# A change to a kernel

A Trainium2 kernel in raw Bass. Each change is traced through the code before it is run; then its result is given, and at the end why.

## The inputs

From the reference program:

~~~python
kernel_name = 'mk_flamingo_gated_d1_seqx_r8_191c3a'
~~~

The reference program's inputs, by name, type and shape:

~~~text
x: float32 [64, 128, 128]
ctx_1024: float32 [64, 77, 128]
g_xattn: float32 [1]
g_ffn: float32 [1]
L0_xattn_wq: float32 [128, 128]
L0_xattn_wk: float32 [128, 128]
L0_xattn_wv: float32 [128, 128]
L0_ffn_Wr: float32 [128, 8]
L0_ffn_br: float32 [8]
L0_ffn_W1: float32 [8, 128, 256]
L0_ffn_b1: float32 [8, 256]
L0_ffn_W2: float32 [8, 256, 128]
L0_ffn_b2: float32 [8, 128]
~~~

## The kernel

This version passes the check below. Parts that the changes do not touch are left out, as marked.

~~~python
from contextlib import ExitStack
import concourse.bass as bass
from concourse import mybir
ALU = mybir.AluOpType
ACT = mybir.ActivationFunctionType
AXIS_X = mybir.AxisListType.X
F32 = mybir.dt.float32
BF16 = mybir.dt.bfloat16
U32 = mybir.dt.uint32
I32 = mybir.dt.int32
EPS = 1e-5
CHUNKS = (8, 12, 12, 12, 12)
DENSE = 8
MAX_LAG = 8
SCORE_LAG = 13
OUT_LAG = 14
# ... lines 17 to 21 left out
def flamingo_kernel(nc, x, ctx_t, g_xattn, g_ffn, w_att_t, w_router, b_router, w1, b1, w2, b2, out):
    B, S, D = x.shape
    NG, _, KEYS4 = ctx_t.shape
    NB = B // NG
    KEYS = KEYS4 // NB
    HEADS, DEPTH = 16, D // 16
    PER = 4
    HG = HEADS // PER
    ROWS = 128 // PER
    E = w_router.shape[1]
    HID = w1.shape[1] // E
    HC = HID // 128
    VW = DEPTH + 1
    WIDE = NB * S
    SCALE = 1.0 / float(DEPTH) ** 0.5
    assert S == 128 and D == 128 and NB == 4 and E == 8
# ... lines 38 to 43 left out
    NMAX, TMAX = max(CHUNKS), max(TILES)
    SB, G0 = sum(CHUNKS), sum(CHUNKS) // NB
    assert SB + DENSE == B and all(n % NB == 0 for n in CHUNKS) and DENSE == 2 * NB
    CHUNK_OF = [c for c, n in enumerate(CHUNKS + (DENSE,)) for _ in range(n)]
    SEQ0.append(SB)
    CHUNK_OF_QUAD = [c for c in range(NC) for _ in range(QUADS[c])]
    LAST_ATT = B + OUT_LAG
# ... lines 51 to 53 left out
    SCATTER_AT, QUAD_AT, ADD_AT = [], [], []
    t = 0
    while len(ADD_AT) < SB:
        late = t >= LAST_ATT
        for _ in range(4 if late else 2):
            last = QUAD0[CHUNK_OF[len(ADD_AT)]] + QUADS[CHUNK_OF[len(ADD_AT)]] - 1 if len(ADD_AT) < SB else NQ
            if len(SCATTER_AT) < SB and PLACED[CHUNK_OF[len(SCATTER_AT)]] < t:
                SCATTER_AT.append(t)
            elif len(QUAD_AT) > last and QUAD_AT[last] + 3 <= t:
                ADD_AT.append(t)
        if len(QUAD_AT) < NQ and t not in RANKED:
            c = CHUNK_OF_QUAD[len(QUAD_AT)]
            whole = SEQ0[c] + CHUNKS[c]
            if len(SCATTER_AT) >= whole and SCATTER_AT[whole - 1] + (2 if late else 4) <= t:
                QUAD_AT.append(t)
        t += 1
    GATHERED = [ADD_AT[b // NB * NB + NB - 1] for b in range(SB)]
# ... lines 71 to 77 stand in the diff
        def sb(name, shape, dt=F32):
            return stack.enter_context(nc.sbuf_tensor(name, shape, dt))
        def sem(name):
            return stack.enter_context(nc.semaphore(name))
        ident = sb("ident", [128, 128])
        ident_b = sb("ident_b", [128, 128], BF16)
        w_att = sb("w_att", [128, 3 * D])
        wq_sb, wk_sb, wv_sb = w_att[:, 0:D], w_att[:, D:2 * D], w_att[:, 2 * D:3 * D]
        w1_sb = sb("w1_sb", [128, E * HID])
        w1_lo = sb("w1_lo", [128, E * HID], BF16)
        w2_sb = sb("w2_sb", [128, E * HC * D])
        wr_sb = sb("wr_sb", [128, E])
        br_sb = sb("br_sb", [128, E])
        b1_cols = sb("b1_cols", [128, E * HC])
# ... lines 92 to 96 left out
        zeros_b = sb("zeros_b", [128, WIDE], BF16)
        ones_k = sb("ones_k", [2 * PER, HG * KEYS4], BF16)
# ... lines 99 to 105 left out
        xs_all = sb("xs_all", [128, B, D])
        ctx_in = [sb(f"ctx_in{i}", [128, KEYS4]) for i in range(2)]
# ... lines 108 to 111 left out
        xn1 = sb("xn1", [128, NB, D])
        xT1 = sb("xT1", [128, WIDE])
        q_hl = [sb(f"q_hl{i}", [128, 2, WIDE], BF16) for i in range(2)]
        k_hl = [sb(f"k_hl{i}", [128, 2, KEYS4], BF16) for i in range(2)]
# ... lines 116 to 124 stand in the diff
        o_norm = sb("o_norm", [128, HEADS, DEPTH])
        stats2 = sb("stats2", [128, 6])
        mv2 = [sb(f"mv2_{i}", [128, NB, 2]) for i in range(2)]
        ve2 = [sb(f"ve2_{i}", [128, NB]) for i in range(2)]
        rstd2 = [sb(f"rstd2_{i}", [128, NB]) for i in range(2)]
        xn2 = sb("xn2", [128, NB, D])
        xT2 = sb("xT2", [128, WIDE])
        rows = [sb(f"rows{i}", [128, NMAX, 2 * D], BF16) for i in range(2)]
# ... lines 133 to 145 left out
        gate_all = sb("gate_all", [128, DENSE, E])
# ... lines 147 to 160 left out
        hidden = sb("hidden", [128, 4, 2, HC, 128])
        ys = [sb(f"ys{i}", [128, 4, D]) for i in range(2)]
        back = [sb(f"back{k}", [128, 16, D]) for k in range(2)]
        dense_rows = q_hl
        dense_hidden = [q_st[i][:].rearrange("p h n -> p (h n)").bitcast(F32).rearrange("p (m n) -> p m n", m=HC)
# ... lines 166 to 176 stand in the diff
        score_bank = [bank("scores0"), bank("scores1")]
        oT_bank = bank("bank_oT")
        o_bank = bank("o")
        group_bank = bank("group")
        hidden_bank = bank("hidden_p")
        y_bank = bank("y")
        router_out = slice(PER * KEYS, PER * KEYS + NB * E)
        def per(name, n):
            return [sem(f"{name}{i}") for i in range(n)]
        s_wa, s_gin, s_w = sem("attention_weights_loaded"), sem("gates_loaded"), sem("expert_weights_loaded")
        s_bias = sem("biases_loaded")
        s_b1c = sem("b1_columns_loaded")
        s_const = sem("constant_planes_stored")
        s_zeros, s_ones = sem("zeros_made"), sem("ones_of_k_made")
        s_dhi, s_dlo, s_drelu, s_dsum = (sem("dense_" + n) for n in ("rows_hi", "rows_lo", "hidden_made", "output_added"))
        s_gall = sem("gates_of_all_experts_step")
        p_dhid, p_dy = sem("pe_dense_hidden"), sem("pe_dense_y")
        s_x = per("x_loaded", NG)
        s_ctx = per("ctx_loaded", 2)
        s_qw, s_kw, s_nw = per("q_stored", 2), per("k_stored", 2), per("max_stored", 2)
        s_qst, s_kst, s_nst = per("q_stacked", 3), per("k_stacked", 3), per("max_stacked", 3)
        s_clear = per("rows_of_tiles_cleared", 2)
        s_scat = per("rows_scattered", NC)
        s_xs = per("tiles_loaded", 3)
        s_yst = per("outputs_stored", 2)
# ... lines 202 to 208 stand in the diff
        s_bn2, s_mv2, s_ve2, s_rstd2, s_xn2 = (sem(n + "2_made") for n in ("stats", "mean_var", "var_eps", "rstd", "xn"))
        s_xT1, s_qhi, s_qlo, s_khi, s_klo, s_v = (sem(n + "_made") for n in ("xT1", "q_hi", "q_lo", "k_hi", "k_lo", "v"))
        s_max, s_nm, s_nmT = sem("max_made"), sem("max_halves_made"), sem("max_turned")
        s_exp, s_oT, s_rden, s_onorm, s_x1 = (sem(n + "_made") for n in ("exp", "oT", "o_rden", "o_norm", "x1"))
        s_xT2, s_rhi, s_rlo, s_logit = (sem(n + "_made") for n in ("xT2", "rows_hi", "rows_lo", "logits"))
        s_rt, s_gexp, s_place = sem("routing_step"), sem("gap_exp_made"), sem("places_of_experts_made")
        s_relu, s_ys, s_half, s_sum = sem("hidden_made"), sem("ys_made"), sem("first_output_added"), sem("second_output_added")
        p_k, p_xT1, p_q, p_v, p_nm = (sem("pe_" + n) for n in ("k", "xT1", "q", "v", "max_turned"))
        p_max, p_st, p_pv, p_oT = (sem("pe_" + n) for n in ("max_scores", "scores", "values", "o_turned"))
        p_xT2, p_rt, p_rank, p_hid, p_y = (sem("pe_" + n) for n in ("xT2", "router", "ranks", "hidden", "y"))
        CHOSEN, BOTH, GATED, ROUTE = 12, 14, 18, 33
        FILLS = 12
        SIZES = CHUNKS + (DENSE,)
        def active(s):
            return 0 <= s < B
        def group_on(g):
            return 0 <= g < NG
# ... lines 226 to 228 left out
        def quads_at(s):
            return [q for q in range(NQ) if QUAD_AT[q] == s]
        def quads_before(s):
# ... lines 232 to 237 stand in the diff
            for t in range(SLOTS):
                slot(t)
        block = stack.enter_context(nc.Block())
        @block.sync
        def _(sp):
            x_g = x.rearrange("(g i) s d -> g s i d", i=NB)
            out_g = out.rearrange("(g i) s d -> g s i d", i=NB)
            def load_x(g):
                sp.dma_start(xs_all[:, NB * g:NB * (g + 1), :], x_g[g]).then_inc(s_x[g], 16)
            def load_ctx(g):
                if g >= 2:
                    sp.wait_ge(p_v, g - 1)
                sp.dma_start(ctx_in[g % 2][:], ctx_t[g]).then_inc(s_ctx[g % 2], 16)
            def store_k(g):
                sp.wait_ge(s_klo, g + 1)
                if g >= 2:
                    sp.wait_ge(s_kst[(g - 2) % 3], 16 * PER * ((g - 2) // 3 + 1))
                for t, half in ((0, 0), (2, 0), (1, 1)):
                    sp.dma_start(k_dram[g % 2][:, t, :, :].rearrange("p h n -> h p n"), k_hl[g % 2][:, half, :]
                                 ).then_inc(s_kw[g % 2], 16)
            def stack_k(g):
                sp.wait_ge(s_kw[g % 2], 48 * (g // 2 + 1))
# ... lines 260 to 266 stand in the diff
                    r = slice(ROWS * j, ROWS * (j + 1))
                    sp.dma_start(k_st[g % 3][r, :, :, j, :], planes[r]).then_inc(s_kst[g % 3], 16)
            def store_q(g):
                sp.wait_ge(s_qlo, g + 1)
                if g >= 2:
                    sp.wait_ge(s_qst[(g - 2) % 3], 16 * ((g - 2) // 3 + 1))
                sp.dma_start(q_dram[g % 2][:, 0:2, :], q_hl[g % 2][:, 0:1, :].to_broadcast(
                    [128, 2, WIDE])).then_inc(s_qw[g % 2], 16)
                sp.dma_start(q_dram[g % 2][:, 2, :], q_hl[g % 2][:, 1, :]).then_inc(s_qw[g % 2], 16)
            def stack_q(g):
                sp.wait_ge(s_qw[g % 2], 32 * (g // 2 + 1))
                if g >= 3:
# ... lines 279 to 291 stand in the diff
                if q >= 3:
                    sp.wait_ge(p_hid, 2 * (q - 2))
                first = 512 * (q - QUAD0[c])
                for h in range(2):
                    sp.dma_start(xsT[q % 3][:, h, :], xs_dram[c % 2][first:first + 512, h * D:(h + 1) * D],
                                 transpose=True).then_inc(s_xs[q % 3], 16)
            def store_out(g):
                if g < G0:
                    sp.wait_ge(s_sum, NB * (g + 1))
                else:
                    sp.wait_ge(s_dsum, NB * E * (g - G0 + 1))
                sp.dma_start(out_g[g], xs_all[:, NB * g:NB * (g + 1), :]).then_inc(s_out, 16)
# ... lines 304 to 322 stand in the diff
                    if t == STORE_AT[g]:
                        store_out(g)
                for q in quads_at(t + 1):
                    load_tiles(q)
            load_x(0)
            sp.dma_start(w_att[:], w_att_t).then_inc(s_wa, 16)
            load_ctx(0)
            load_x(1)
            load_ctx(1)
            slots(slot)
            sp.wait_ge(s_out, 16 * NG)
        @block.tensor
        def _(pe):
            mm = nc.tensor.matmul
            def seq_cut(b, width):
                return slice((b % NB) * width, (b % NB + 1) * width)
            def project_k(g):
                pe.wait_ge(s_ctx[g % 2], 16 * (g // 2 + 1))
                if g >= 4:
                    pe.wait_ge(s_xT2, clip(g - 3, NG))
                elif g >= 1:
                    pe.wait_ge(s_v, g)
                mm(group_bank[:, 0:KEYS4], wk_sb, ctx_in[g % 2][:], start=True, stop=True).then_inc(p_k, 1)
            def turn_x1(g):
                pe.wait_ge(s_klo, g + 1)
                pe.wait_ge(s_xn1, NB * (g + 1))
                for i in range(NB):
                    last = nc.tensor.transpose(group_bank[:, i * S:(i + 1) * S], xn1[:, i, :], ident[:])
                last.then_inc(p_xT1, 1)
            def project_q(g):
                pe.wait_ge(s_xT1, g + 1)
                mm(group_bank[:], wq_sb, xT1[:], start=True, stop=True).then_inc(p_q, 1)
            def project_v(g):
                pe.wait_ge(s_qlo, g + 1)
                for i in range(NB):
                    last = mm(group_bank[0:KEYS, i * D:(i + 1) * D], ctx_in[g % 2][:, i * KEYS:(i + 1) * KEYS], wv_sb,
                              start=True, stop=True, skip_group_check=True)
                last.then_inc(p_v, 1)
            def turn_x2(g):
                pe.wait_ge(s_v, clip(g + 4, NG))
                if g + 4 > NG:
                    pe.wait_ge(s_xT2, g)
                pe.wait_ge(s_xn2, NB * (g + 1))
                for i in range(NB):
                    last = nc.tensor.transpose(group_bank[:, i * S:(i + 1) * S], xn2[:, i, :], ident[:])
                last.then_inc(p_xT2, 1)
            def max_scores(b, h):
                g = b // NB
# ... lines 371 to 394 stand in the diff
                    last = mm(score_bank[h % 2][0:KEYS, j * S:(j + 1) * S], k_st[g % 3][:, h, b % NB, j, :],
                              q_st[g % 3][:, h, seq_cut(b, S)], start=True, stop=True, skip_group_check=True)
                last.then_inc(p_st, 1)
            def values(b, h):
                g = b // NB
                if h == 0:
# ... lines 401 to 403 left out
                    else:
                        pe.wait_ge(s_ozero, 1)
                pe.wait_ge(s_exp, HG * b + h + 1)
                for j in range(PER):
                    last = mm(oT_bank[ROWS * j:ROWS * j + VW, h * S:(h + 1) * S], v_cols[g % 3][:, b % NB, h * PER + j, :],
                              probs[h][:, j * S:(j + 1) * S], start=True, stop=True, skip_group_check=True)
                last.then_inc(p_pv, 1)
# ... lines 411 to 417 stand in the diff
                    last = nc.tensor.transpose(o_bank[:, h * S:(h + 1) * S], oT[:, h * S:(h + 1) * S], ident[:])
                last.then_inc(p_oT, 1)
            def route(g, t):
                if g == 0:
                    pe.wait_ge(s_bias, 16 * 3)
                pe.wait_ge(s_max, clip(HG * (t - MAX_LAG) + 2, HG * B))
                if g:
                    pe.wait_ge(s_logit, g)
                pe.wait_ge(s_xT2, g + 1)
                for i in range(NB):
                    last = mm(max_bank[:, router_out][:, i * E:(i + 1) * E], xT2[:, i * S:(i + 1) * S], wr_sb[:],
                              start=True, stop=True, skip_group_check=True)
                last.then_inc(p_rt, 1)
            def ranks(c):
# ... lines 432 to 435 left out
                o = y_bank[:, 0:(n + 1) * E]
                mm(o, before_b[:], both[:, 0:n + 1, :].rearrange("p n e -> p (n e)"), start=True, stop=False,
                   skip_group_check=True)
                for k in range(n):
                    last = mm(o[:, (k + 1) * E:], ones_sq[:], both[:, k:k + 1, :].to_broadcast([128, n - k, E]),
# ... lines 441 to 443 left out
            def name_weights(q):
# ... lines 445 to 448 left out
                _, held[q] = nc.values_load_multi_w_load_instructions(
                    tile_w[c % 2][0:1, at_tile:at_tile + 4], engines=[mybir.EngineType.PE], min_val=0,
                    max_val=(E - 1) * HID, skip_runtime_bounds_check_because="DVE clamps the expert's number to 0..7")
            def hidden_part(q, half):
                k = 2 * q + half
                if half == 0:
                    pe.wait_ge(s_xs[q % 3], 32 * (q // 3 + 1))
# ... lines 456 to 469 stand in the diff
                        last = mm(o, w_hi[:, at_w], tiles[:, 1, cut], start=False, stop=True, skip_group_check=True)
                last.then_inc(p_hid, 1)
            def rows_out(q):
                pe.wait_ge(s_relu, 2 * q + 2)
                if q:
                    pe.wait_ge(s_ys, q)
                if ranks_before(QUAD_AT[q] + 1):
                    pe.wait_ge(s_place, ranks_before(QUAD_AT[q] + 1))
                for t in range(4):
                    w = held[q][t]
                    o = y_bank[:, t * 128:(t + 1) * 128]
                    mm(o, ones_b[:], b2_split[:, bass.ds(w, 128)], start=True, stop=False, skip_group_check=True)
                    for m in range(HC):
                        last = mm(o, hidden[:, (2 * q + t // 2) % 4, t % 2, m, :], w2_sb[:, bass.ds(w + m * 128, 128)],
                                  start=False, stop=(m == HC - 1), skip_group_check=True)
                last.then_inc(p_y, 1)
                del held[q]
            def dense_units(n):
                g, e = G0 + n // E, n % E
                if n == 0:
                    pe.wait_ge(s_exp, HG * B)
                if e == 0:
                    pe.wait_ge(s_dlo, n // E + 1)
                if n:
                    pe.wait_ge(s_drelu, HC * n)
                w_hi = upper(w1_sb[:])
                for m in range(HC):
                    cut = slice(e * HID + m * 128, e * HID + (m + 1) * 128)
                    mm(score_bank[m][:], w_hi[:, cut], dense_rows[g % 2][:, 0, :], start=True, stop=False,
                       skip_group_check=True)
                    mm(score_bank[m][:], w1_lo[:, cut], dense_rows[g % 2][:, 0, :], start=False, stop=False,
                       skip_group_check=True)
                    mm(score_bank[m][:], w_hi[:, cut], dense_rows[g % 2][:, 1, :], start=False, stop=True,
                       skip_group_check=True).then_inc(p_dhid, 1)
            def dense_out(n):
                e = n % E
                to = (oT_bank, o_bank)[n % 2]
                pe.wait_ge(s_drelu, HC * (n + 1))
                if n == 0:
# ... lines 509 to 515 stand in the diff
                    o = to[:, i * D:(i + 1) * D]
                    mm(o, ones_b[:], b2_split[:, e * HID:e * HID + D], start=True, stop=False, skip_group_check=True)
                    for m in range(HC):
                        last = mm(o, dense_hidden[n % 2][:, m, i * S:(i + 1) * S],
                                  w2_sb[:, (e * HC + m) * D:(e * HC + m + 1) * D], start=False, stop=(m == HC - 1),
                                  skip_group_check=True)
                last.then_inc(p_dy, 1)
            def slot(t):
                u, r = t // NB, t % NB
                mx, sc, ob = t - MAX_LAG, t - SCORE_LAG, t - OUT_LAG
# ... lines 526 to 532 stand in the diff
                    max_scores(mx, 0)
                if r == 0 and group_on(u - 1):
                    project_k(u - 1)
                if r == 2 and group_on(u - 1):
# ... lines 537 to 547 left out
                if r == 0 and group_on(u - 5):
# ... lines 549 to 556 left out
                if r == 1 and group_on(u - 1):
                    turn_x1(u - 1)
                if r == 3 and group_on(u - 1):
# ... lines 560 to 571 left out
                if r == 3 and group_on(u - 4):
# ... lines 573 to 578 left out
            pe.wait_ge(s_wa, 16)
            pe.wait_ge(s_ident, 2)
            slots(slot)
# ... lines 582 to 592 stand in the diff
                    act.wait_ge(p_oT, b)
                copy(oT[:], oT_bank[:]).then_inc(s_oT, 1)
            def exp_scores(b, h):
                act.wait_ge(p_st, HG * b + h + 1)
                if b:
                    act.wait_ge(p_pv, HG * (b - 1) + h + 1)
                nc.scalar.activation(probs[h][:], score_bank[h % 2][0:KEYS, :], ACT.Exp, scale=SCALE).then_inc(s_exp, 1)
            def k_high(g):
# ... lines 601 to 603 left out
                copy(k_hl[g % 2][:, 0, :], group_bank[:, 0:KEYS4]).then_inc(s_khi, 1)
            def q_high(g):
# ... lines 606 to 608 left out
                copy(q_hl[g % 2][:, 0, :], group_bank[:]).then_inc(s_qhi, 1)
            def turned_x1(g):
# ... lines 611 to 613 left out
                copy(xT1[:], group_bank[:]).then_inc(s_xT1, 1)
            def v_columns(g):
# ... lines 616 to 618 left out
                if g >= 3:
                    act.wait_ge(p_pv, HG * NB * (g - 2))
                copy(v_cols[g % 3][:, :, :, 0:DEPTH], group_bank[0:KEYS, :].rearrange(
                    "p (i h d) -> p i h d", i=NB, h=HEADS)).then_inc(s_v, 1)
            def turned_x2(g):
# ... lines 624 to 626 left out
                copy(xT2[:], group_bank[:]).then_inc(s_xT2, 1)
            def rows_high(g):
# ... lines 629 to 634 left out
                copy(rows[c % 2][:, i:i + NB, 0:D], xn2[:]).then_inc(s_rhi, 1)
            held = {}
            def name_biases(q):
# ... lines 638 to 643 left out
                _, held[q] = nc.values_load_multi_w_load_instructions(
                    tile_b[c % 2][0:1, at_tile:at_tile + 4], engines=[mybir.EngineType.Activation], min_val=0,
                    max_val=(E - 1) * HC, skip_runtime_bounds_check_because="DVE clamps the expert's number to 0..7")
            def relu(q, half):
                k = 2 * q + half
# ... lines 649 to 659 stand in the diff
                act.wait_ge(p_y, q + 1)
                if q >= 2:
                    act.wait_ge(s_yst[q % 2], 16 * (q // 2))
                copy(ys[q % 2][:].rearrange("p t d -> p (t d)"), y_bank[:]).then_inc(s_ys, 1)
# ... lines 664 to 676 left out
            def b2_part(k):
                halves = b2_split[:].rearrange("p (e t d) -> p e t d", e=E, t=2)[:, :, 0, :]
                r = slice(32 * k, 32 * k + 1)
                part = (upper(b2_rows[r, :]), upper(b2_rest[r, :]), b2_rows[r, :])[k]
                act.wait_ge(s_fill, FILLS)
                act.wait_ge(s_b2s, 2)
                copy(halves[r], part.rearrange("p (e d) -> p e d", e=E)).then_inc(s_b2s, 1)
            def dense_rows_high(g):
                act.wait_ge(s_xT2, g + 1)
                act.wait_ge(s_qw[g % 2], 32 * (NG // 2))
                copy(dense_rows[g % 2][:, 0, :], xT2[:]).then_inc(s_dhi, 1)
            def dense_relu(n):
                for m in range(HC):
                    j = (n % E) * HC + m
                    act.wait_ge(p_dhid, HC * n + m + 1)
# ... lines 692 to 694 left out
                        act.wait_ge(s_b1c, 16)
                    nc.scalar.activation(dense_hidden[n % 2][:, m, :], score_bank[m][:], ACT.Relu,
                                         bias=b1_cols[:, j:j + 1]).then_inc(s_drelu, 1)
# ... lines 698 to 704 stand in the diff
                    first = part * (t - (14, 30)[i])
                    act.dma_start(xs_dram[i][first:first + part, :].rearrange("(t p) w -> p t w", p=128),
                                  zeros_b[:, None, 0:2 * D].to_broadcast([128, TMAX // 8, 2 * D])
                                  ).then_inc(s_clear[i], 16)
                if 22 <= t < 30:
                    part = E * HID // 4
                    if t < 26:
                        act.dma_start(w1_sb[:, (t - 22) * part:(t - 21) * part], w1[:, (t - 22) * part:(t - 21) * part]
                                      ).then_inc(s_w, 16)
# ... lines 714 to 723 stand in the diff
                    store_y(q)
                for n in dense_at(t):
                    dense_relu(n)
                if active(sc):
                    exp_scores(sc, 0)
                if r == 0 and group_on(u - 1):
                    k_high(u - 1)
                if r == 2 and group_on(u - 1):
# ... lines 732 to 741 left out
                if r == 1 and group_on(u - 1):
                    turned_x1(u - 1)
                if r == 3 and group_on(u - 1):
# ... lines 745 to 749 left out
                if r == 3 and group_on(u - 4):
# ... lines 751 to 758 left out
                if t == GATED_ALL:
                    gap_exponent(NC)
            act.wait_ge(s_zeros, 1)
            for i in range(2):
                act.dma_start(k_dram[i][:, 3, :, :], zeros_b[0:ROWS, None, 0:KEYS4].to_broadcast([ROWS, HG, KEYS4])
                              ).then_inc(s_const, 16)
# ... lines 765 to 770 stand in the diff
                act.dma_start(k_dram[i][::4, 3, :, :].rearrange("p h n -> p (h n)"), ones_k[:]).then_inc(s_const, 16)
            act.dma_start(wr_sb[:], w_router).then_inc(s_bias, 16)
            act.dma_start(br_sb[:], b_router.partition_broadcast(128)).then_inc(s_bias, 16)
# ... lines 774 to 778 left out
        def _(dve):
# ... lines 780 to 827 left out
            def rows_low(g):
                c, i = place_of(NB * g)
                dve.wait_ge(s_rhi, g + 1)
                V.tensor_tensor(rows[c % 2][:, i:i + NB, D:2 * D], xn2[:], rows[c % 2][:, i:i + NB, 0:D],
                                ALU.subtract).then_inc(s_rlo, 1)
            def k_low(g):
                dve.wait_ge(s_khi, g + 1)
                V.tensor_tensor(k_hl[g % 2][:, 1, :], group_bank[:, 0:KEYS4], k_hl[g % 2][:, 0, :],
                                ALU.subtract).then_inc(s_klo, 1)
            def q_low(g):
                dve.wait_ge(s_qhi, g + 1)
                V.tensor_tensor(q_hl[g % 2][:, 1, :], group_bank[:], q_hl[g % 2][:, 0, :],
                                ALU.subtract).then_inc(s_qlo, 1)
# ... lines 841 to 856 stand in the diff
            def heads_normed(b):
                heads = o_bank[:].rearrange("p (h v) -> p h v", h=HEADS)
# ... lines 859 to 865 left out
                V.tensor_tensor(o_norm[:], heads[:, :, 0:DEPTH], o_rden[:].unsqueeze(2).to_broadcast(
# ... lines 867 to 875 left out
            def make_logits(g):
# ... lines 877 to 880 left out
                V.tensor_tensor(logits[:, i:i + NB, :], max_bank[:, router_out].rearrange("p (i e) -> p i e", i=NB),
                                br_sb[:, None, :].to_broadcast([128, NB, E]), ALU.add).then_inc(s_logit, 1)
            def choose(c, k):
# ... lines 884 to 891 left out
                V.tensor_reduce(best[k][:, 0:n], values, AXIS_X, ALU.max).then_inc(s_rt, 1)
                dve.wait_ge(s_rt, r + 1)
                V.tensor_tensor(is_best[k][:, 0:n, :], values, best[k][:, 0:n].unsqueeze(2).to_broadcast(cube),
                                ALU.is_equal).then_inc(s_rt, 1)
                dve.wait_ge(s_rt, r + 2)
                V.tensor_tensor(ranked[k][:, 0:n, :], is_best[k][:, 0:n, :],
                                countdown[:, None, :].to_broadcast(cube), ALU.mult).then_inc(s_rt, 1)
                dve.wait_ge(s_rt, r + 3)
                V.tensor_reduce(rank_no[k][:, 0:n], ranked[k][:, 0:n, :], AXIS_X, ALU.max).then_inc(s_rt, 1)
                dve.wait_ge(s_rt, r + 4)
                V.tensor_tensor(chosen[k][:, 0:n, :], ranked[k][:, 0:n, :],
                                rank_no[k][:, 0:n].unsqueeze(2).to_broadcast(cube), ALU.is_equal).then_inc(s_rt, 1)
# ... lines 904 to 929 left out
            def gates_of_all():
                first, second = (gate[k][NC % 4][:, 0:DENSE].unsqueeze(2).to_broadcast([128, DENSE, E]) for k in range(2))
                dve.wait_ge(s_rt, ROUTE * NC + CHOSEN + 4)
                V.tensor_tensor(placed[0][:, 0:DENSE, :], chosen[0][:, 0:DENSE, :], first, ALU.mult).then_inc(s_gall, 1)
                V.tensor_tensor(placed[1][:, 0:DENSE, :], chosen[1][:, 0:DENSE, :], second, ALU.mult).then_inc(s_gall, 1)
                dve.wait_ge(s_gall, 2)
                V.tensor_tensor(gate_all[:], placed[0][:, 0:DENSE, :], placed[1][:, 0:DENSE, :], ALU.add).then_inc(s_gall, 1)
# ... lines 937 to 940 left out
            def dense_add(n):
# ... lines 942 to 950 left out
                for i in range(NB):
                    to = xs_all[:, NB * g + i, :]
# ... lines 953 to 955 left out
            def count_tiles(c):
# ... lines 957 to 960 left out
                V.tensor_tensor(more_rows[:, :, 0:n], ranks[:, n, :].unsqueeze(2).to_broadcast([128, E, n]),
                                tile_rows[:, None, 0:n].to_broadcast([128, E, n]), ALU.is_gt).then_inc(s_rt, 1)
                dve.wait_ge(s_rt, r + 1)
                V.tensor_reduce(n_tiles[:], more_rows[:, :, 0:n], AXIS_X, ALU.add).then_inc(s_rt, 1)
# ... lines 965 to 968 left out
                V.tensor_reduce(tile_end[:], tile_end_parts[:], AXIS_X, ALU.add).then_inc(s_rt, 1)
# ... lines 970 to 975 left out
            def find_places(c, k):
# ... lines 977 to 981 left out
                V.tensor_reduce(at_f[k][:, 0:n], placed[k][:, 0:n, :], AXIS_X, ALU.add).then_inc(s_rt, 1)
# ... lines 983 to 987 left out
            def name_experts(c):
                T, r = TILES[c], ROUTE * c + GATED + 11
                V.tensor_tensor(past[:, 0:T, :], tile_no[:, 0:T].unsqueeze(2).to_broadcast([128, T, E]),
                                tile_end[:, None, :].to_broadcast([128, T, E]), ALU.is_ge).then_inc(s_rt, 1)
                dve.wait_ge(s_rt, r + 1)
                V.tensor_reduce(past_sum[:, 0:T], past[:, 0:T, :], AXIS_X, ALU.add).then_inc(s_rt, 1)
# ... lines 994 to 996 left out
                if c >= 2:
                    dve.wait_ge(s_relu, 2 * QUAD0[c - 1])
# ... lines 999 to 1002 left out
            def add_experts(b):
                g = b // NB
                c, i = place_of(b)
                to = xs_all[:, b, :]
# ... lines 1007 to 1013 left out
            def split_experts(part):
                half = slice(part * (E * HID // 2), (part + 1) * (E * HID // 2))
                dve.wait_ge(s_w, 16 * 8)
                V.tensor_tensor(w1_lo[:, half], w1_sb[:, half], upper(w1_sb[:])[:, half],
# ... lines 1018 to 1033 left out
            def slot(t):
                u, r = t // NB, t % NB
                mx, ob = t - MAX_LAG, t - OUT_LAG
                if r == 1 and group_on(u - 1):
                    normed1(u - 1)
                if r == 3 and group_on(u - 4):
# ... lines 1040 to 1044 left out
                if r == 0 and G0 <= u - 5 < NG:
# ... lines 1046 to 1050 left out
                if r == 0 and group_on(u - 1):
                    k_low(u - 1)
                if r == 2 and group_on(u - 1):
                    q_low(u - 1)
                if r == 0 and group_on(u - 5):
# ... lines 1056 to 1070 left out
                if active(mx):
                    head_max(mx, 3)
                if active(ob):
# ... lines 1074 to 1085 stand in the diff
                    if ROUTED[c] <= t <= PLACED[c]:
                        routing_step(c, t - ROUTED[c])
                if t == GATED_ALL:
                    choose(NC, 0)
                    choose(NC, 1)
# ... lines 1091 to 1097 stand in the diff
        def _(pool):
            G = nc.gpsimd
            def rstd1_of(g):
# ... lines 1101 to 1103 left out
                G.tensor_tensor(rstd1[g % 2][:], ve1[g % 2][:], power[:], ALU.pow).then_inc(s_rstd1, 1)
            def rstd2_of(g):
# ... lines 1106 to 1108 left out
                G.tensor_tensor(rstd2[g % 2][:], ve2[g % 2][:], power[:], ALU.pow).then_inc(s_rstd2, 1)
            def scatter(b):
# ... lines 1111 to 1119 left out
                for k in range(2):
                    G.indirect_dma_start(out=xs_dram[c % 2], out_offset=bass.IndirectOffsetOnAxis(
                        ap=at[k][c % 4][:, i:i + 1], axis=0), in_=rows[c % 2][:, i, :],
                        in_offset=None).then_inc(s_scat[c], 16)
            def gather(b):
# ... lines 1125 to 1132 left out
                for k in range(2):
                    G.indirect_dma_start(out=back[k][:, b % 16, :], out_offset=None,
# ... lines 1135 to 1137 left out
            def split_bias(of, rest, done):
                pool.wait_ge(s_bias, 16 * 3)
                G.tensor_tensor(rest, of, upper(of), ALU.subtract).then_inc(done, 1)
                pool.wait_ge(done, 1)
                G.tensor_tensor(of[64:96], rest[64:96], upper(rest[64:96]), ALU.subtract).then_inc(done, 1)
                pool.wait_ge(done, 2)
            def slot(t):
                u, r = t // NB, t % NB
                if r == 0 and group_on(u - 1):
# ... lines 1147 to 1153 stand in the diff
                        scatter(b)
                for b in range(SB):
# ... lines 1156 to 1161 stand in the diff
            for t in (ident, ident_b):
                G.affine_select(out=t[:], in_=t[:], compare_op=ALU.not_equal, fill=1.0, base=0,
                                pattern=[[-1, 128]], channel_multiplier=1).then_inc(s_ident, 1)
            G.memset(power[:], -0.5).then_inc(s_power, 1)
            G.memset(ones_b[:], 1.0).then_inc(s_fill, 1)
            G.memset(b2_split[:], 0.0).then_inc(s_fill, 1)
            G.memset(ones_sq[:], 1.0).then_inc(s_fill, 1)
            G.memset(upto_one[:], 1.0).then_inc(s_fill, 1)
            for t in v_cols:
                G.memset(t[:, :, :, DEPTH], 1.0).then_inc(s_fill, 1)
            pool.wait_ge(s_power, 1)
            pool.wait_ge(s_fill, 4)
            G.affine_select(out=before_b[:], in_=ones_sq[:], compare_op=ALU.is_gt, fill=0.0, base=0,
                            pattern=[[1, 128]], channel_multiplier=-1).then_inc(s_fill, 1)
            G.affine_select(out=upto[:], in_=upto_one[:], compare_op=ALU.is_ge, fill=0.0, base=0,
                            pattern=[[1, E], [-1, E]], channel_multiplier=0).then_inc(s_fill, 1)
            G.iota(countdown[:], pattern=[[-1, E]], base=E, channel_multiplier=0,
                   allow_small_or_imprecise_dtypes=True).then_inc(s_fill, 1)
            G.iota(tile_rows[:], pattern=[[128, NMAX]], base=0, channel_multiplier=0,
                   allow_small_or_imprecise_dtypes=True).then_inc(s_fill, 1)
            G.iota(tile_no[:], pattern=[[1, TMAX]], base=0, channel_multiplier=0,
                   allow_small_or_imprecise_dtypes=True).then_inc(s_fill, 1)
            slots(slot)
def kernel(x, ctx_1024, g_xattn, g_ffn, L0_xattn_wq, L0_xattn_wk, L0_xattn_wv, L0_ffn_Wr, L0_ffn_br,
# ... lines 1186 to 1191 left out
    B, K, D = ctx.shape
    E, _, H = np.asarray(L0_ffn_W1).shape
    group = 4
    arrays = {
        "x": x,
        "ctx_t": ctx.reshape(B // group, group, K, D).transpose(0, 3, 1, 2).reshape(B // group, D, group * K),
# ... lines 1198 to 1200 left out
        "w1": np.asarray(L0_ffn_W1).transpose(1, 0, 2).reshape(D, E * H),
        "b1": np.asarray(L0_ffn_b1).reshape(E * H // 128, 128).T,
        "w2": np.asarray(L0_ffn_W2).reshape(E * H // 128, 128, D).transpose(1, 0, 2).reshape(128, E * H // 128 * D),
        "b2": np.asarray(L0_ffn_b2).reshape(E * D),
# ... lines 1205 to 1207 left out
    aps = [nc.dram_tensor(k, v.shape, mybir.dt.from_np(v.dtype), kind="ExternalInput").ap()
           for k, v in arrays.items()]
    out = nc.dram_tensor("out", x.shape, F32, kind="ExternalOutput").ap()
# ... lines 1211 to 1213 left out
~~~

## The check

Each version is built for the chip and then run in the instruction-level simulator with its race detector on. The run must end, and the outputs must be finite and agree with the reference within bounds. A version can fail by a data race, a semaphore race, a deadlock, NaN or inf, wrong values, a read of memory that it has not written, or a refusal by the build. The simulator fills memory that was never written with NaN and refuses most reads of bytes that still belong to an earlier tile. The race detector takes semaphore waits and drains, with what follows from them, as order. Queue order serves between TensorE's matmuls and transposes, except in the row-tile case below; on another engine it does not order a compute instruction's write after an earlier compute instruction's read, whatever the distance. It also counts as data races, when nothing orders them, two engines on one PSUM bank and 32-partition quadrant, reads included; two matmuls from different row tiles of one tiling mode into one bank and quadrant; and two Pool instructions in which different Q7 cores both read or both write the same 16 partitions, the cores being counted from each operand's start partition. A wait on an engine's compute instruction covers its earlier compute instructions. Most reads of SBUF or PSUM bytes last written under another tensor's name are refused, padding included.

## Change 1, to the kernel above

~~~diff
--- before.py
+++ after.py
@@ -71,7 +71,11 @@
     SUM_AT = [GATHERED[b] + (2 if GATHERED[b] >= LAST_ATT else 4 + b % NB // 2) for b in range(SB)]
     assert SUM_AT == sorted(SUM_AT)
     GATED_ALL = B - NB + ROUTER_LAG
-    DENSE_AT = [GATED_ALL + 1 + n for n in range(DENSE // NB * E)]
+    DENSE_AT = []
+    t = GATED_ALL + 1
+    while len(DENSE_AT) < DENSE // NB * E:
+        DENSE_AT.append(t)
+        t += 2 if t < QUAD_AT[-1] else 1
     STORE_AT = [SUM_AT[NB * g + NB - 1] + 2 for g in range(G0)] + [DENSE_AT[E - 1] + 2, DENSE_AT[2 * E - 1] + 2]
     SLOTS = max(STORE_AT) + 1
     with ExitStack() as stack:
@@ -116,9 +120,9 @@
         v_cols = [sb(f"v_cols{i}", [KEYS, NB, HEADS, VW]) for i in range(3)]
         q_st = [sb(f"q_st{i}", [128, HG, WIDE], BF16) for i in range(3)]
         k_st = [sb(f"k_st{i}", [128, HG, NB, PER, KEYS], BF16) for i in range(3)]
-        neg_max = sb("neg_max", [128, PER, HG, NB])
-        nm_hl = sb("nm_hl", [128, PER, 2, HG * NB], BF16)
-        nmT = sb("nmT", [128, S], BF16)
+        neg_max = sb("neg_max", [128, 2, PER, HG, NB // 2])
+        nm_hl = sb("nm_hl", [128, PER, 2, HG * NB // 2], BF16)
+        nmT = sb("nmT", [128 // 2, S], BF16)
         probs = [sb(f"probs{h}", [KEYS, PER * S]) for h in range(HG)]
         oT = sb("oT", [128, HG * S])
         o_rden = sb("o_rden", [128, HEADS])
@@ -166,11 +170,11 @@
                         for i in range(2)]
         q_dram = [nc.dram_tensor(f"q_dram{i}", [128, 4, WIDE], BF16).ap() for i in range(2)]
         k_dram = [nc.dram_tensor(f"k_dram{i}", [ROWS, 4, HG, KEYS4], BF16).ap() for i in range(2)]
-        nm_dram = [nc.dram_tensor(f"nm_dram{i}", [128, S], BF16).ap() for i in range(2)]
+        nm_dram = [nc.dram_tensor(f"nm_dram{i}", [128 // 2, S], BF16).ap() for i in range(2)]
         xs_dram = [nc.dram_tensor(f"xs_dram{i}", [TMAX * 128, 2 * D], BF16).ap() for i in range(2)]
         ys_dram = [nc.dram_tensor(f"ys_dram{i}", [TMAX * 128, D], F32).ap() for i in range(2)]
         flat = "p a b -> p (a b)"
-        b2_rows, b2_rest = (rows[k][:].rearrange(flat).bitcast(F32)[0:96, 0:E * D] for k in range(2))
+        b2_rows, b2_rest = (back[k][:].rearrange(flat)[0:96, 0:E * D] for k in range(2))
         def bank(name):
             return stack.enter_context(nc.psum_tensor(name, [128, 512], F32))
         max_bank = bank("max_scores")
@@ -202,7 +206,7 @@
         s_back = per("outputs_gathered", NG)
         s_out = sem("result_stored")
         s_power, s_ident0, s_ident, s_fill = sem("power_filled"), sem("ident_cleared"), sem("ident_made"), sem("constants_made")
-        s_ozero, s_kzero = sem("bank_oT_cleared"), sem("k_stacks_cleared")
+        s_ozero, s_kzero0, s_kzero = sem("bank_oT_cleared"), sem("first_k_stack_cleared"), sem("k_stacks_cleared")
         s_wlo, s_b2s = sem("w1_lo_made"), sem("b2_split_step")
         s_tanh = sem("tanh_made")
         s_bn1, s_mv1, s_ve1, s_rstd1, s_xn1 = (sem(n + "1_made") for n in ("stats", "mean_var", "var_eps", "rstd", "xn"))
@@ -232,6 +236,10 @@
             return len([q for q in range(NQ) if QUAD_AT[q] < s])
         def ranks_before(s):
             return len([c for c in range(NC) if RANKED[c] < s])
+        def max_to(b, h):
+            return (max_bank, score_bank[0], score_bank[1], y_bank)[h] if b < NB else max_bank
+        def two_banks(q):
+            return QUAD_AT[q] >= GATED_ALL
         def dense_at(s):
             return [n for n in range(len(DENSE_AT)) if DENSE_AT[n] == s]
         def slots(slot):
@@ -260,7 +268,10 @@
                 if g >= 3:
                     sp.wait_ge(p_st, HG * NB * (g - 2))
                 if g < 3:
-                    sp.wait_ge(s_kzero, g + 1)
+                    if g == 0:
+                        sp.wait_ge(s_kzero0, 1)
+                    else:
+                        sp.wait_ge(s_kzero, g)
                     sp.wait_ge(s_const, 96)
                 planes = k_dram[g % 2].rearrange("p t h (i k) -> (p t) (h i) k", i=NB)
                 for j in range(PER):
@@ -279,13 +290,13 @@
                     sp.wait_ge(p_st, HG * NB * (g - 2))
                 sp.dma_start(q_st[g % 3][:], q_dram[g % 2].rearrange("(h p) t n -> (p t) h n", h=HG)
                              ).then_inc(s_qst[g % 3], 16)
-            def store_max(g):
-                sp.wait_ge(s_nmT, g + 1)
-                sp.dma_start(nm_dram[g % 2], nmT[:]).then_inc(s_nw[g % 2], 16)
-            def stack_max(g):
-                sp.wait_ge(s_nw[g % 2], 16 * (g // 2 + 1))
-                sp.dma_start(q_st[g % 3][3::16].rearrange("p h n -> p (h n)"),
-                             nm_dram[g % 2].rearrange("(a b) q -> a (b q)", a=2 * PER)).then_inc(s_nst[g % 3], 16)
+            def store_max(g, half):
+                sp.wait_ge(s_nmT, 2 * g + half + 1)
+                sp.dma_start(nm_dram[half], nmT[:]).then_inc(s_nw[half], 16)
+            def stack_max(g, half):
+                sp.wait_ge(s_nw[half], 16 * (g + 1))
+                sp.dma_start(q_st[g % 3][3::16, :, half * 2 * S:(half + 1) * 2 * S],
+                             nm_dram[half].rearrange("(a h i) q -> a h (i q)", a=2 * PER, h=HG)).then_inc(s_nst[g % 3], 16)
             def load_tiles(q):
                 c = CHUNK_OF_QUAD[q]
                 sp.wait_ge(s_scat[c], 32 * CHUNKS[c])
@@ -304,19 +315,23 @@
             def slot(t):
                 u, r = t // NB, t % NB
                 if r == 0 and group_on(u - 3):
-                    store_max(u - 3)
+                    store_max(u - 3, 1)
                 if r == 0 and group_on(u - 1):
                     store_k(u - 1)
-                if r == 0 and group_on(u - 3):
-                    stack_max(u - 3)
+                if r == 1 and group_on(u - 3):
+                    stack_max(u - 3, 1)
                 if r == 1 and group_on(u - 1):
                     stack_k(u - 1)
-                if r == 1 and group_on(u + 2):
-                    load_x(u + 2)
-                if r == 1 and u >= 2 and group_on(u):
-                    load_ctx(u)
+                if r == 2 and group_on(u - 2):
+                    store_max(u - 2, 0)
                 if r == 2 and group_on(u - 1):
                     store_q(u - 1)
+                if r == 2 and group_on(u + 2):
+                    load_x(u + 2)
+                if r == 2 and u >= 2 and group_on(u):
+                    load_ctx(u)
+                if r == 3 and group_on(u - 2):
+                    stack_max(u - 2, 0)
                 if r == 3 and group_on(u - 1):
                     stack_q(u - 1)
                 for g in range(NG):
@@ -371,24 +386,27 @@
                 if b % NB == 0 and h == 0:
                     pe.wait_ge(s_qst[g % 3], 16 * (g // 3 + 1))
                     pe.wait_ge(s_kst[g % 3], 16 * PER * (g // 3 + 1))
-                if HG * b + h > 0:
-                    pe.wait_ge(s_max, HG * b + h)
+                n = HG * b + h + 1 - (HG if b < NB else 1)
+                if n > 0:
+                    pe.wait_ge(s_max, n)
                 if h == 2 and b % NB == 0 and g >= 3:
                     pe.wait_ge(s_logit, g - 2)
-                mm(max_bank[:, 0:PER * KEYS], q_st[g % 3][:, h, seq_cut(b, S)],
+                mm(max_to(b, h)[:, 0:PER * KEYS], q_st[g % 3][:, h, seq_cut(b, S)],
                    k_st[g % 3][:, h, b % NB, :, :].rearrange("p j k -> p (j k)"), start=True, stop=True,
                    skip_group_check=True).then_inc(p_max, 1)
-            def turn_max(g):
-                pe.wait_ge(s_nm, 2 * (g + 1))
-                b = NB * (g + 3) - 1 - OUT_LAG
+            def turn_max(g, half):
+                pe.wait_ge(s_nm, 2 * (2 * g + half + 1))
+                b = NB * (g + 2) + 2 * half + 1 - OUT_LAG
                 if active(b):
                     pe.wait_ge(s_onorm, b + 1)
-                nc.tensor.transpose(o_bank[:].bitcast(BF16)[:, 0:S], nm_hl[:].rearrange("p j t c -> p (j t c)"),
+                nc.tensor.transpose(o_bank[:].bitcast(BF16)[0:64, 0:S], nm_hl[:].rearrange("p j t c -> p (j t c)"),
                                     ident_b[:]).then_inc(p_nm, 1)
             def scores(b, h):
                 g = b // NB
                 if b % NB == 0 and h == 0:
-                    pe.wait_ge(s_nst[g % 3], 16 * (g // 3 + 1))
+                    pe.wait_ge(s_nst[g % 3], 32 * (g // 3) + 16)
+                if b % NB == 2 and h == 0:
+                    pe.wait_ge(s_nst[g % 3], 32 * (g // 3) + 32)
                 if HG * b + h >= 2:
                     pe.wait_ge(s_exp, HG * b + h - 1)
                 for j in range(PER):
@@ -411,7 +429,9 @@
             def turn_o(b, t):
                 pe.wait_ge(s_oT, b + 1)
                 if t % NB == 0 and group_on(t // NB - 3):
-                    pe.wait_ge(s_nmT, t // NB - 2)
+                    pe.wait_ge(s_nmT, 2 * (t // NB - 2))
+                if t % NB == 2 and group_on(t // NB - 2):
+                    pe.wait_ge(s_nmT, 2 * (t // NB - 2) + 1)
                 if b:
                     pe.wait_ge(s_onorm, b)
                 for h in range(HG):
@@ -456,14 +476,20 @@
                 if q == 0 and half == 0:
                     pe.wait_ge(s_wlo, 2)
                     pe.wait_ge(s_b2s, 5)
-                if k:
+                if two_banks(q) and half:
+                    pe.wait_ge(s_xT2, NG)
+                    pe.wait_ge(s_relu, k - 1)
+                elif two_banks(q) and two_banks(q - 1):
+                    pe.wait_ge(s_relu, k - 1)
+                elif k:
                     pe.wait_ge(s_relu, k)
+                to = group_bank if two_banks(q) and half else hidden_bank
                 w_hi, tiles = upper(w1_sb[:]), xsT[q % 3]
                 for t in range(2 * half, 2 * half + 2):
                     w = held[q][t]
                     cut = slice(t * 128, (t + 1) * 128)
                     for m in range(HC):
-                        o = hidden_bank[:, ((t % 2) * HC + m) * 128:((t % 2) * HC + m + 1) * 128]
+                        o = to[:, ((t % 2) * HC + m) * 128:((t % 2) * HC + m + 1) * 128]
                         at_w = bass.ds(w + m * 128, 128)
                         mm(o, w_hi[:, at_w], tiles[:, 0, cut], start=True, stop=False, skip_group_check=True)
                         mm(o, w1_lo[:, at_w], tiles[:, 0, cut], start=False, stop=False, skip_group_check=True)
@@ -509,7 +535,7 @@
                     pe.wait_ge(s_oT, B)
                 if n == 1:
                     pe.wait_ge(s_onorm, B)
-                    pe.wait_ge(s_nmT, NG)
+                    pe.wait_ge(s_nmT, 2 * NG)
                 if n >= 2:
                     pe.wait_ge(s_dsum, NB * (n - 1))
                 for i in range(NB):
@@ -526,7 +552,9 @@
                 for q in quads_at(t):
                     name_weights(q)
                 if r == 0 and group_on(u - 3):
-                    turn_max(u - 3)
+                    turn_max(u - 3, 1)
+                if r == 2 and group_on(u - 2):
+                    turn_max(u - 2, 0)
                 if active(sc):
                     scores(sc, 0)
                 if active(mx):
@@ -582,11 +610,15 @@
         @block.scalar
         def _(act):
             copy = nc.scalar.copy
-            def turned_max(g):
-                act.wait_ge(p_nm, g + 1)
-                if g:
-                    act.wait_ge(s_nw[(g - 1) % 2], 16 * ((g - 1) // 2 + 1))
-                copy(nmT[:], o_bank[:].bitcast(BF16)[:, 0:S]).then_inc(s_nmT, 1)
+            def clear_k(i):
+                copy(k_st[i][:].rearrange("p h i j k -> p (h i) (j k)"), zeros_b[:, None, 0:KEYS4].to_broadcast(
+                    [128, HG * NB, KEYS4])).then_inc(s_kzero, 1)
+            def turned_max(g, half):
+                k = 2 * g + half
+                act.wait_ge(p_nm, k + 1)
+                if k:
+                    act.wait_ge(s_nw[(k - 1) % 2], 16 * ((k - 1) // 2 + 1))
+                copy(nmT[:], o_bank[:].bitcast(BF16)[0:64, 0:S]).then_inc(s_nmT, 1)
             def output_rows(b):
                 act.wait_ge(p_pv, HG * (b + 1))
                 if b:
@@ -649,11 +681,12 @@
                 act.wait_ge(p_hid, k + 1)
                 if q >= 2:
                     act.wait_ge(p_y, q - 1)
+                of = group_bank if two_banks(q) and half else hidden_bank
                 for i in range(2):
                     for m in range(HC):
                         j = i * HC + m
                         last = nc.scalar.activation(
-                            hidden[:, k % 4, i, m, :], hidden_bank[:, j * 128:(j + 1) * 128], ACT.Relu,
+                            hidden[:, k % 4, i, m, :], of[:, j * 128:(j + 1) * 128], ACT.Relu,
                             bias=b1_cols[:, bass.ds(held[q][2 * half + i] + m, 1)])
                 last.then_inc(s_relu, 1)
             def outputs(q):
@@ -698,7 +731,9 @@
             def slot(t):
                 u, r = t // NB, t % NB
                 sc, ob = t - SCORE_LAG, t - OUT_LAG
-                if t == 5:
+                if t == 6:
+                    clear_k(2)
+                if t == 10:
                     act.dma_start(b2_rows, b2.partition_broadcast(96)).then_inc(s_bias, 16)
                 if 14 <= t < 22 or 30 <= t < 38:
                     i, part = t // 30, TMAX // 8 * 128
@@ -714,10 +749,12 @@
                     else:
                         act.dma_start(w2_sb[:, (t - 26) * part:(t - 25) * part], w2[:, (t - 26) * part:(t - 25) * part]
                                       ).then_inc(s_w, 16)
-                if t in (11, 12, 13):
-                    b2_part(t - 11)
+                if t in (16, 17, 18):
+                    b2_part(t - 16)
                 if r == 0 and group_on(u - 3):
-                    turned_max(u - 3)
+                    turned_max(u - 3, 1)
+                if r == 2 and group_on(u - 2):
+                    turned_max(u - 2, 0)
                 if active(ob):
                     output_rows(ob)
                 for q in quads_at(t - 2):
@@ -765,6 +802,7 @@
                 act.dma_start(q_dram[i][:, 3, :], zeros_b[:]).then_inc(s_const, 16)
             act.dma_start(gates_in[:, 0:1], g_xattn.partition_broadcast(128)).then_inc(s_gin, 16)
             act.dma_start(gates_in[:, 1:2], g_ffn.partition_broadcast(128)).then_inc(s_gin, 16)
+            clear_k(1)
             act.wait_ge(s_const, 64)
             act.wait_ge(s_ones, 1)
             for i in range(2):
@@ -841,16 +879,16 @@
             def head_max(b, h):
                 g, i = b // NB, b % NB
                 dve.wait_ge(p_max, HG * b + h + 1)
-                if i == 0 and h == 0 and g:
-                    dve.wait_ge(s_nm, 2 * g)
-                V.tensor_reduce(neg_max[:, :, h, i], max_bank[:, 0:PER * KEYS].rearrange("p (j k) -> p j k", j=PER),
-                                AXIS_X, ALU.max, negate=True).then_inc(s_max, 1)
-            def max_halves(g):
-                maxes = neg_max[:].rearrange("p j h i -> p (j h i)")
+                if i % 2 == 0 and h == 0 and g:
+                    dve.wait_ge(s_nm, 2 * (2 * g - 1 + i // 2))
+                V.tensor_reduce(neg_max[:, i // 2, :, h, i % 2], max_to(b, h)[:, 0:PER * KEYS].rearrange(
+                    "p (j k) -> p j k", j=PER), AXIS_X, ALU.max, negate=True).then_inc(s_max, 1)
+            def max_halves(g, half):
+                maxes = neg_max[:, half].rearrange("p j h i -> p (j h i)")
                 hi = upper(maxes).rearrange("p (j c) -> p j c", j=PER)
-                dve.wait_ge(s_max, HG * NB * (g + 1))
-                if g:
-                    dve.wait_ge(p_nm, g)
+                dve.wait_ge(s_max, HG * (NB * g + 2 * half + 2))
+                if 2 * g + half:
+                    dve.wait_ge(p_nm, 2 * g + half)
                 V.tensor_copy(nm_hl[:, :, 0, :], hi).then_inc(s_nm, 1)
                 V.tensor_tensor(nm_hl[:, :, 1, :], maxes.rearrange("p (j c) -> p j c", j=PER), hi,
                                 ALU.subtract).then_inc(s_nm, 1)
@@ -1074,12 +1112,10 @@
                     mean_var2(ob)
                 if r == 3 and group_on(u):
                     var_eps1(u)
-                if r == 3 and group_on(u - 2):
-                    max_halves(u - 2)
+                if r % 2 == 1 and group_on(u - 2):
+                    max_halves(u - 2, r // 2)
                 if r == 1 and group_on(u - 4):
                     var_eps2(u - 4)
-                if t in (3, 5):
-                    V.memset(k_st[t // 2][:], 0.0).then_inc(s_kzero, 1)
                 if t in (33, 34):
                     split_experts(t - 33)
                 for c in range(NC):
@@ -1091,7 +1127,6 @@
                     make_gates(NC)
                     gates_of_all()
             V.memset(zeros_b[:], 0.0).then_inc(s_zeros, 1)
-            V.memset(k_st[0][:], 0.0).then_inc(s_kzero, 1)
             V.memset(oT_bank[:], 0.0).then_inc(s_ozero, 1)
             slots(slot)
         @block.gpsimd
@@ -1147,7 +1182,7 @@
                     rstd1_of(u - 1)
                 if r == 2 and group_on(u - 4):
                     rstd2_of(u - 4)
-                if t == 10:
+                if t == 14:
                     split_bias(b2_rows, b2_rest, s_b2s)
                 for b in range(SB):
                     if SCATTER_AT[b] == t:
@@ -1156,6 +1191,7 @@
                     if ADD_AT[b] == t:
                         gather(b)
             G.memset(ones_k[:], 1.0).then_inc(s_ones, 1)
+            G.memset(k_st[0][:], 0.0).then_inc(s_kzero0, 1)
             G.memset(ident[:], 0.0).then_inc(s_ident0, 1)
             G.memset(ident_b[:], 0.0).then_inc(s_ident0, 1)
             pool.wait_ge(s_ident0, 2)
~~~

### Trace

1. The diff in order.
- `DENSE_AT` becomes a loop that steps 2 until the last quad.
- `nm_hl`, `nmT` and `nm_dram` shrink to two-sequence halves, and `neg_max` is regrouped into two such halves.
- `b2_rows` and `b2_rest` move from `rows` to `back`.
- `s_kzero0` is new.
- `max_to` sends the maxima of b < 4 over four banks, and `two_banks` puts late second halves in `group_bank`.
- SP: `stack_k` waits, `store_max` and `stack_max` run per half, loads move to r == 2.
- PE: `max_scores`, `turn_max`, `scores`, `turn_o`, `hidden_part` and `dense_out` waits change.
- ACT: `clear_k`, `turned_max`, `relu`, and the b2 slots move.
- DVE: `head_max` and `max_halves` change, the k_st memsets go. Pool: the memset of `k_st[0]` comes, `split_bias` moves to 14.

2. Shapes of the halves. `neg_max[:, half]` is 4·4·2 = 32 values per partition. `nm_hl` is 4·2·8 = 64 columns, so the transpose gives [64, 128], which is what `[0:64, 0:S]`, `nmT` and `nm_dram` hold. Row order is (j t)(h i): 8·4·2. `"(a h i) q -> a h (i q)"` gives [8, 4, 256], and the destination `[3::16, :, half*256:(half+1)*256]` is 8 partitions, 4, 256. They agree, and the columns match n = i·S + q.

3. Does `neg_max` get overwritten early? For i = 0, `s_nm >= 2*(2g-1)` means `max_halves(g-1, 0)` has run. For i = 2, 4g means `max_halves(g-1, 1)` has run. `max_halves(g,0)` sits in slot 4g+9, the slot of b = 4g+1, and waits `s_max` HG(4g+2). `nm_hl` is guarded by `p_nm >= 2g+half`. No hole here.

4. `o_bank`. `turn_max(g,0)` is in PE slot 4g+10 with b = 4g-5; the last `turn_o` was slot 4g+9, b = 4g-5. For half 1, slot 4g+12, b = 4g-3, which matches slot 4g+11. `turn_o` in slot 4g+10 waits `s_nmT` 2g+1, and in slot 4g+12 waits 2(g+1). The bank is handed over correctly in both directions.

5. `max_to` for b < 4. `n = HG*b+h+1-4` waits for the previous sequence's maximum in the same bank. b = 0 has none. b = 4, h = 0 in slot 12 waits `s_max` 16, so every DVE read of `score_bank` and `y_bank` is finished before `scores(0,0)` in slot 13 follows on the PE queue. Banks are safe.

6. `k_st` clears. Pool writes `k_st[0]` (bf16, SBUF) with `s_kzero0` and `stack_k(0)` waits 1. ACT clears 1 before its slots and 2 in slot 6; `stack_k(1)` waits `s_kzero` 1, `stack_k(2)` in slot 13 waits 2. One engine makes both increments, in order. The view (h i)(j k) is 16 by KEYS4, and the `zeros_b` source follows `act.wait_ge(s_zeros, 1)`. Every stack is zeroed before its DMA.

7. `b2_rows` in `back`: 1024 of 2048 fp32 per partition. DMA in ACT slot 10, split in Pool slot 14 behind `s_bias` 48, parts in 16 to 18 behind `s_b2s` 2. Could a gather overwrite `back` early? PE's first `hidden_part` waits `s_b2s` 5, and outputs to gather come through `p_y`, `s_ys` and the stores. The gather's own waits are left out. Nothing printed shows a fault.

8. `two_banks`. With both q and q-1 late, half 0 waits `s_relu` k-1 = 2q-1, the relu of (q-1, 0), which read `hidden_bank`. Half 1 waits k-1 = 2q, the relu of (q-1, 1), which read `group_bank`, and also `s_xT2` NG. The first late q takes the full k for half 0. `relu` picks the same bank. Consistent.

9. `s_nw[half]`. `store_max(g, half)` adds 16 and SP waits 16(g+1) before going on to the next store on that semaphore. `turned_max` of k waits for store k-1 before it rewrites `nmT`. Each wait has one possible source set.

10. `s_nst[g % 3]` now takes two DMAs per group, `stack_max(g, 0)` and `stack_max(g, 1)`, each `.then_inc(s_nst[g % 3], 16)`. PE waits `32*(g//3)+16` at b%NB == 0 and `+32` at b%NB == 2. Can the second DMA be in flight before the first has landed? For g = 0, `stack_max(0,0)` is issued in SP slot 11 and `stack_max(0,1)` in slot 13. The second needs `s_nw[1] >= 16`, so `store_max(0,1)`, `s_nmT` 2, `p_nm` 2, `s_nm` 4 and `s_max` 16.

11. Does any link in that chain contain `s_nst`? `turn_max(0,1)` is in PE slot 12, before `scores(0,0)` in slot 13, the first PE wait on `s_nst[0]`. Its maxima for b = 2, 3 read columns 256 to 511 and wait only `s_qst`, `s_kst`, `s_max`. The SP waits between slots 11 and 13 (`stack_q(1)`, `store_max(0,1)`, `store_k(2)`) name `s_qw`, `s_nmT`, `s_klo` and at most `s_kst`. None waits for the first stack. In a middle group, g = 4, the slots are 27 and 29 with the PE wait in slot 29, and `s_onorm` there concerns b = 13, of group 3. The same gap appears.

12. So at `scores(4g,0)` the value 32(g//3)+16 can be reached by part of the first DMA's increments plus part of the second's. The Trainium skill, on DMA bandwidth and descriptors, states that two DMAs in flight sharing one semaphore let a wait pass before the earlier one has landed, and that completion is not FIFO per issuing engine. Both being on SP gives no order. The wait for 32 is the full sum and is sound; reuse at g+3 is behind `p_st`.

13. Was this so before? There was one DMA per group on each of the three semaphores, and the reuse by g+3 came through `stack_q`'s `p_st` wait. The fault is new with the halves. The other changed multi-DMA counts wait for full totals: `s_bias` 48, `s_const` 64 then 96.

14. Remaining moves. `load_ctx(u)` at r == 2 waits `p_v` u-1, made by `project_v` of group u-2, an earlier slot; `load_x(u+2)` is still ahead of its use. `dense_out` waits `s_nmT` 2·NG, which is the total number of turns. No cycle appears.

15. Weighing. The halves' arithmetic, banks and clears hold. The intermediate wait on `s_nst`, with a second unordered DMA on that semaphore, exists structurally for every group, first at `scores(0,0)`. The forecast is a semaphore race; the possible data race on `q_st` is its consequence and ranks second.

Verdict before the run: it fails with a semaphore race (chance of passing: 8 in 100).

### Result

The version failed with a semaphore race.

~~~text
SemaphoreRace: SP (I-106) increments semaphore 145:max_stacked0 from 16 to 32 and is not ordered after PE (I-776)'s wait for it >= 16, which can be met by SP (I-95) (incremented it to 16) and also by this update: on hardware the wait may pass after either.
~~~

## Trying a fix

Steps 10 to 12 found it: `max_stacked0` is `s_nst[0]`, SP's I-95 and I-106 match `stack_max(0, 0)` and `stack_max(0, 1)`, and PE's I-776 is the wait for 16 in `scores(0, 0)`. The second increment must follow the first; an SP wait supplies that for all groups without another semaphore.

~~~diff
--- before.py
+++ after.py
@@ -296,4 +296,6 @@
             def stack_max(g, half):
                 sp.wait_ge(s_nw[half], 16 * (g + 1))
+                if half:
+                    sp.wait_ge(s_nst[g % 3], 32 * (g // 3) + 16)
                 sp.dma_start(q_st[g % 3][3::16, :, half * 2 * S:(half + 1) * 2 * S],
                              nm_dram[half].rearrange("(a h i) q -> a h (i q)", a=2 * PER, h=HG)).then_inc(s_nst[g % 3], 16)
~~~

The second half's DMA is now issued only after the first half's full 16 have arrived, so its increment is ordered after those that PE's wait counts. The first DMA never depends on the second, so the SP wait adds no cycle. Reuse by group g+3 stays behind `p_st` in `stack_q`. The totals of 16 and 32 are unchanged. What remains is a hidden fault in the moved b2 buffers or the two-bank hidden parts, whose neighbouring lines are partly left out. Chance of passing: 82 in 100.

The patched version passed the check.

The run confirms that SP's added wait removes the race; the patched version was not run on a chip. The patch cures the fault. What SP issues after that wait follows the landing of the first. No like place shows in printed lines.

## Why change 1 failed

The message and the Trainium skill's page on DMA bandwidth and descriptors decide it: with two DMAs in flight on one semaphore, an intermediate count can be met before the first has landed. An increment left out of a wait's count is safe once it is ordered after the wait or after the increments that the wait counted. Here it was ordered after neither. Before the change, a single stack per group and `stack_q`'s `p_st` wait protected these lines.

A chip is likely not harmed. Both patterns have a slowest dimension of 8, so likely k = 8 and the sequencer posts 8 for each DMA at once. The chain between the stacks likely orders them on a chip: SP waits for the full count of `store_max(g, 1)`, a later DMA of its own queue, before it issues the second.

The trace in hindsight. Steps 10 to 12 decided it, and their slots 11, 13 and 27, 29, the PE slots 13 and 29, and b = 13 hold when recounted. Step 13 lists the 64 of `s_const` as a full total, but it is an intermediate sum of 96; it is safe because ACT issues the last two DMAs only after its wait for 64. Step 7 leaves the gather's waits open, as it says. Step 14's "an earlier slot" for `project_v` rests on left-out PE lines. The patched version keeps the bank sharing, clears, `b2_rows` move and `two_banks` waits, so its pass settles those doubts for the checker. The possible data race on `q_st`, ranked second, did not show in the patched version.

To carry over. When a change splits one DMA into two on the same semaphore and adds a wait for the intermediate sum, check that the second DMA is issued only after that wait has passed or after the first DMA's full count has arrived; otherwise wait for the full sum or give each DMA its own semaphore, even on one issuing engine.
